# A change to a kernel

A Trainium2 kernel in Tile. Each change is traced through the code before it is run; then its result is given, and at the end why.

## The inputs

The reference program's inputs, by name, type and shape:

~~~text
L0_attn_hidden_states: float32 [8, 2048, 256]
L0_attn_W_in: float32 [256, 1288]
L0_attn_conv_w: float32 [768, 4]
L0_attn_conv_b: float32 [768]
L0_attn_dt_bias: float32 [8]
L0_attn_A_log: float32 [8]
L0_attn_D: float32 [8]
L0_attn_norm_w: float32 [512]
L0_attn_W_out: float32 [512, 256]
L0_ffn_gate_w: float32 [256, 8]
L0_ffn_gate_b: float32 [8]
L0_ffn_expert_w: float32 [8, 256, 256]
L0_ffn_expert_b: float32 [8, 256]
L0_c: float32 [8, 256]
L0_wmod: float32 [256, 1536]
~~~

## The kernel

This version passes the check below.

~~~python
import heapq
from contextlib import ExitStack
import concourse.bass as bass
import concourse.tile as tile
from concourse import mybir
from concourse.bass import ts
from concourse.masks import make_identity, make_upper_triangular
from concourse._compat import with_exitstack
F32 = mybir.dt.float32
AF = mybir.ActivationFunctionType
ALU = mybir.AluOpType
AX = mybir.AxisListType
P = 128
D_STATE = 128
D_CONV = 4
HEADDIM = 64
THRESHOLD = 0.1
EPS = 1e-5
GATE_MIN = 0.25
@with_exitstack
def kernel_body(
    ctx: ExitStack,
    tc: tile.TileContext,
    x: bass.AP,
    w_in: bass.AP,
    conv_w: bass.AP,
    conv_b: bass.AP,
    dt_bias: bass.AP,
    a_log: bass.AP,
    d_skip: bass.AP,
    norm_w: bass.AP,
    w_out: bass.AP,
    gate_w: bass.AP,
    gate_b: bass.AP,
    expert_w: bass.AP,
    expert_b: bass.AP,
    cond: bass.AP,
    wmod: bass.AP,
    out: bass.AP,
):
    nc = tc.nc
    B, L, DM = x.shape
    NPROJ = w_in.shape[1]
    DI = w_out.shape[0]
    NH = dt_bias.shape[0]
    NE = gate_w.shape[1]
    CD = conv_w.shape[0]
    KD = DM // P
    MI = DI // P
    MC = CD // P
    MB, MCC = MI, MI + 1
    T = 512
    NC = T // P
    NSB = L // T
    HALO = D_CONV - 1
    QD = P // NC
    assert NH <= QD and NH == 2 * MI and D_STATE == P and L % T == 0 and DI == NH * HEADDIM and DI <= 512 and CD == DI + 2 * P
    n_names = [0]
    def new(pool, shape, tag, bufs=None):
        n_names[0] += 1
        kw = {} if bufs is None else {"bufs": bufs}
        return pool.tile(shape, F32, tag=tag, name=f"{tag}_{n_names[0]}", **kw)
    const = ctx.enter_context(tc.tile_pool(name="const", bufs=1))
    psum = ctx.enter_context(tc.tile_pool(name="psum", bufs=1, space=bass.MemoryType.PSUM))
    BANKS = {"ex": 2, "pj": 2, "y": 1, "m": 3}
    def bank(use="m"):
        return new(psum, [P, 512], f"bank_{use}", bufs=BANKS[use])
    ident = new(const, [P, P], "ident")
    make_identity(nc, ident)
    upper = new(const, [P, P], "upper")
    make_upper_triangular(nc, upper, val=1.0, diag=True)
    ones = new(const, [P, P], "ones")
    nc.gpsimd.memset(ones, 1.0)
    neg_half = new(const, [P, NC], "neg_half")
    nc.gpsimd.memset(neg_half, -0.5)
    ctx.enter_context(tc.manual_schedule())
    io = ctx.enter_context(tc.tile_pool(name="io", bufs=4))
    mod_pp = new(const, [P, 4, KD, B], "mod_pp")
    ct = new(const, [P, KD, B], "ct")
    wgate = new(const, [P, KD, 2, DM], "wgate")
    with tc.tile_pool(name="setup", bufs=1) as setup:
        wpp = new(setup, [P, KD, 4, DM], "wpp")
        for n, part in enumerate((0, 1, 3, 4)):
            nc.sync.dma_start(
                out=wpp[:, :, n, :],
                in_=wmod[:, ts(part, DM)].rearrange("(k p) n -> p k n", p=P),
            )
        cond_sb = new(setup, [B, DM], "cond_sb")
        nc.scalar.dma_start(out=cond_sb, in_=cond)
        nc.scalar.activation(cond_sb, cond_sb, AF.Silu)
        for k in range(KD):
            ps = bank()
            nc.tensor.transpose(ps[:, :B], cond_sb[:, ts(k, P)], ident[:B, :B])
            nc.vector.tensor_copy(ct[:, k, :], ps[:, :B])
        for n in range(4):
            for d in range(KD):
                ps = bank()
                for k in range(KD):
                    nc.tensor.matmul(
                        ps[:, :B],
                        wpp[:, k, n, ts(d, P)],
                        ct[:, k, :],
                        start=(k == 0),
                        stop=(k == KD - 1),
                    )
                nc.vector.tensor_scalar(
                    mod_pp[:, n, d, :], ps[:, :B], float(n % 2), None, ALU.add
                )
    w_in_sb = new(const, [P, KD, NPROJ], "w_in_sb")
    nc.sync.dma_start(out=w_in_sb, in_=w_in.rearrange("(k p) n -> p k n", p=P))
    conv_w_sb = new(const, [P, MC, D_CONV], "conv_w_sb")
    conv_b_sb = new(const, [P, MC], "conv_b_sb")
    wo_n = new(const, [P, MI, DM], "wo_n")
    norm_sb = new(const, [P, MI], "norm_sb")
    gate_w_sb = new(const, [P, KD, QD], "gate_w_sb")
    nc.gpsimd.memset(gate_w_sb, 0.0)
    with nc.allow_non_contiguous_dma(reason="small vectors, a channel per partition"):
        nc.scalar.dma_start(out=conv_w_sb, in_=conv_w.rearrange("(m p) k -> p m k", p=P))
        nc.scalar.dma_start(out=conv_b_sb, in_=conv_b.rearrange("(m p) -> p m", p=P))
        nc.scalar.dma_start(out=norm_sb, in_=norm_w.rearrange("(m p) -> p m", p=P))
    with nc.allow_non_contiguous_dma(reason="a row of a few columns per partition"):
        nc.scalar.dma_start(
            out=gate_w_sb[:, :, :NE], in_=gate_w.rearrange("(k p) e -> p k e", p=P)
        )
    heads = {}
    t = new(const, [P, NE], "gate_b")
    nc.scalar.dma_start(out=t, in_=gate_b.partition_broadcast(P))
    heads["gate_b"] = t
    for name, v in (("dt_bias", dt_bias), ("a_log", a_log)):
        t = new(const, [P, 1], name)
        nc.gpsimd.memset(t, 0.0)
        for c in range(NC):
            nc.scalar.dma_start(out=t[c * QD : c * QD + NH, :], in_=v.unsqueeze(1))
        heads[name] = t
    d_ch = new(const, [P, MI], "d_ch")
    for q in range(2):
        nc.scalar.dma_start(
            out=d_ch[ts(q, HEADDIM), :],
            in_=d_skip.rearrange("(m q) -> q m", q=2)[q].partition_broadcast(HEADDIM),
        )
    for g, part in enumerate((2, 5)):
        nc.sync.dma_start(
            out=wgate[:, :, g, :],
            in_=wmod[:, ts(part, DM)].rearrange("(k p) n -> p k n", p=P),
        )
    nc.sync.dma_start(out=wo_n, in_=w_out.rearrange("(m p) o -> p m o", p=P))
    we_sb = new(const, [P, KD, NE, DM], "we_sb")
    for e in range(NE):
        nc.sync.dma_start(
            out=we_sb[:, :, e, :], in_=expert_w[e].rearrange("(k p) o -> p k o", p=P)
        )
    eb_sb = new(const, [P, DM], "eb_sb")
    for c in range(NC):
        nc.scalar.dma_start(out=eb_sb[c * QD : c * QD + NE, :], in_=expert_b)
    w_dt = new(const, [P, KD, QD], "w_dt")
    nc.gpsimd.memset(w_dt, 0.0)
    nc.gpsimd.tensor_copy(w_dt[:, :, :NH], w_in_sb[:, :, DI + CD : NPROJ])
    a_pos = new(const, [P, 1], "a_pos")
    nc.scalar.activation(a_pos, heads["a_log"], AF.Exp)
    for m in range(MI):
        nc.gpsimd.tensor_scalar(
            wo_n[:, m, :], wo_n[:, m, :], norm_sb[:, m : m + 1], None, ALU.mult
        )
    pb = ctx.enter_context(tc.tile_pool(name="per_batch", bufs=2))
    blk = ctx.enter_context(tc.tile_pool(name="block", bufs=2))
    chk = ctx.enter_context(tc.tile_pool(name="chunk", bufs=2))
    sml = ctx.enter_context(tc.tile_pool(name="small", bufs=2))
    dram = ctx.enter_context(tc.tile_pool(name="dram", bufs=2, space=bass.MemoryType.DRAM))
    events, clock, n_events = [], [0.0], [0]
    def at(time, stage):
        heapq.heappush(events, (time, n_events[0], stage))
        n_events[0] += 1
    def after(delay, stage):
        at(clock[0] + delay, stage)
    def run():
        while events:
            clock[0], _, stage = heapq.heappop(events)
            delay = next(stage, None)
            if delay is not None:
                after(delay, stage)
    taken, given = {use: [] for use in BANKS}, {}
    def take(use):
        mine = taken[use]
        while len(mine) >= BANKS[use] and clock[0] < given.get(
            mine[-BANKS[use]].tensor.name, 1e9
        ):
            yield 0.2
        mine.append(bank(use))
        return mine[-1]
    def give(ps):
        given[ps.tensor.name] = clock[0] + READ_TIME
    def until(d, *steps):
        while any(step not in d for step in steps):
            yield 0.2
    order = [(b, s) for b in range(B) for s in range(NSB)]
    info = [{} for _ in order]
    gated, carry = {}, {}
    def per_head(t):
        return t.unsqueeze(2).to_broadcast([P, NH, HEADDIM])
    def by_head(t):
        return t.rearrange("p (h d) -> p h d", d=HEADDIM)
    def over(t):
        return t.unsqueeze(2).to_broadcast([P, NC, NE])
    def fetch(n):
        b, s = order[n]
        info[n]["x"] = xt = new(io, [P, NC, DM], "xt")
        nc.sync.dma_start(out=xt, in_=x[b, ts(s, T), :].rearrange("(c p) d -> p c d", p=P))
        yield
    def batch_gates(b):
        rows = new(pb, [P, KD, P], "rows", bufs=1)
        nc.vector.tensor_copy(rows, ct[:, :, b : b + 1].to_broadcast([P, KD, P]))
        yield 1.0
        ps = yield from take("m")
        for k in range(KD):
            nc.tensor.matmul(
                ps, rows[:, k, :], wgate[:, k].rearrange("p g n -> p (g n)"),
                start=(k == 0), stop=(k == KD - 1),
            )
        yield 2.5
        sign = new(pb, [P, 2 * DM], "sign", bufs=1)
        gates = new(pb, [P, 2, DM], "gates")
        gf = gates.rearrange("p g n -> p (g n)")
        nc.vector.tensor_scalar(sign, ps, 0.0, 2.0, ALU.is_ge, ALU.mult)
        nc.vector.tensor_scalar(gf, ps, -1.0, None, ALU.mult)
        nc.vector.scalar_tensor_tensor(gf, ps, GATE_MIN, gf, ALU.max, ALU.max)
        nc.vector.scalar_tensor_tensor(gf, sign, -1.0, gf, ALU.add, ALU.mult)
        give(ps)
        yield 3.0
        wo = new(pb, [P, MI, DM], "wo")
        nc.gpsimd.tensor_mul(wo, wo_n, gates[:, 0:1, :].to_broadcast([P, MI, DM]))
        gated[b] = wo, gates[:, 1:2, :]
    def inv_sqrt(res, src, scale):
        n = res.shape[1]
        nc.gpsimd.tensor_scalar(res, src, scale, EPS, ALU.mult, ALU.add)
        nc.gpsimd.tensor_tensor(res, res, neg_half[:, :n], ALU.pow)
    def statistics(src, mv, c):
        stats = new(sml, [P, 6], "stats")
        nc.vector.bn_stats(stats, src[:, c, :])
        nc.vector.bn_aggr(mv[:, c, :], stats)
    def modulated(src, mv, b, half, keep):
        rstd = new(sml, [P, NC], "rstd")
        inv_sqrt(rstd, mv[:, :, 1], 1.0)
        yield 3.0
        shift = new(sml, [P, NC], "shift")
        nc.vector.scalar_tensor_tensor(shift, mv[:, :, 0], -1.0, rstd, ALU.mult, ALU.mult)
        yield 1.5
        xn = new(blk, [P, NC, DM], "xn", bufs=1)
        for c in range(NC):
            nc.scalar.activation(
                xn[:, c, :], src[:, c, :], AF.Identity,
                bias=shift[:, c : c + 1], scale=rstd[:, c : c + 1],
            )
            yield 0.6
        yield 6.0
        ht = new(blk, [P, KD, T], f"ht{half}", bufs=1 + half)
        for d in range(KD):
            ps = yield from take("m")
            for c in range(NC):
                nc.tensor.transpose(ps[:, ts(c, P)], xn[:, c, ts(d, P)], ident)
            yield 1.0
            nc.scalar.activation(
                ht[:, d, :], ps, AF.Identity,
                bias=mod_pp[:, 2 * half, d, b : b + 1],
                scale=mod_pp[:, 2 * half + 1, d, b : b + 1],
            )
            give(ps)
            yield 0.8
        keep["ht", half] = ht
    def first_norm(n):
        b, s = order[n]
        d = info[n]
        yield from until(d, "x")
        mv = new(sml, [P, NC, 2], "mv0")
        for c in range(NC):
            statistics(d["x"], mv, c)
            yield 0.6
        yield from modulated(d["x"], mv, b, 0, d)
    def conv(n, m, ps):
        acc = info[n]["xbc"][:, m, :]
        nc.scalar.activation(
            acc, ps, AF.Identity,
            bias=conv_b_sb[:, m : m + 1], scale=conv_w_sb[:, m, HALO : HALO + 1],
        )
        nc.scalar.copy(info[n]["halo"][:, m, :], ps[:, T - HALO :])
        yield 1.1
        for k in range(HALO):
            ahead = HALO - k
            nc.vector.scalar_tensor_tensor(
                acc[:, ahead:], ps[:, : T - ahead], conv_w_sb[:, m, k : k + 1], acc[:, ahead:],
                ALU.mult, ALU.add,
            )
            if k == HALO - 1:
                give(ps)
                info[n]["conv", m] = True
            yield 0.75
    def conv_ahead(n):
        if order[n][1] == 0:
            return
        halo = info[n - 1]["halo"]
        def taps(k):
            return conv_w_sb[:, :, k : k + 1].to_broadcast([P, MC, HALO - k])
        fix = info[n]["fix"] = new(blk, [P, MC, HALO], "fix")
        nc.gpsimd.tensor_mul(fix, halo, taps(0))
        for k in range(1, HALO):
            part = new(sml, [P, MC, HALO], "fix_part")[:, :, : HALO - k]
            nc.gpsimd.tensor_mul(part, halo[:, :, k:], taps(k))
            nc.gpsimd.tensor_add(fix[:, :, : HALO - k], fix[:, :, : HALO - k], part)
            yield 0.8
        info[n]["fixed"] = True
    def project_xbc(n):
        d = info[n]
        yield from until(d, ("ht", 0))
        ht = d["ht", 0]
        after(5.0, conv_ahead(n))
        d["halo"] = new(blk, [P, MC, HALO], "halo")
        d["xbc"] = new(blk, [P, MC, T], "xbc")
        for m in range(MC):
            ps = yield from take("pj")
            for k in range(KD):
                nc.tensor.matmul(
                    ps, w_in_sb[:, k, DI + m * P : DI + (m + 1) * P], ht[:, k, :],
                    start=(k == 0), stop=(k == KD - 1),
                )
            after(2.0, conv(n, m, ps))
            if m == 0:
                after(1.9, steps_of_time(n))
            yield XBC_STEP
    def silu_xbc(n):
        d = info[n]
        yield from until(d, *(("conv", m) for m in range(MC)))
        xbc = d["xbc"]
        if order[n][1] > 0:
            yield from until(d, "fixed")
            nc.vector.tensor_add(xbc[:, :, :HALO], xbc[:, :, :HALO], info[n]["fix"])
            yield 0.4
        for m in range(0, MC, 2):
            nc.scalar.activation(xbc[:, m : m + 2, :], xbc[:, m : m + 2, :], AF.Silu)
            yield 2.0
        d["xbc_silu"] = True
    def silu_z(n, m, ps):
        nc.scalar.activation(info[n]["zs"][:, m, :], ps, AF.Silu)
        info[n]["z_silu", m] = True
        give(ps)
        yield
    def project_z(n):
        d = info[n]
        yield from until(d, "xbc")
        ht = d["ht", 0]
        d["zs"] = new(blk, [P, MI, T], "zs")
        for m in range(MI):
            ps = yield from take("pj")
            for k in range(KD):
                nc.tensor.matmul(
                    ps, w_in_sb[:, k, ts(m, P)], ht[:, k, :],
                    start=(k == 0), stop=(k == KD - 1),
                )
            after(2.2, silu_z(n, m, ps))
            yield Z_STEP
    def steps_of_time(n):
        d = info[n]
        ht = d["ht", 0]
        dt_ps = yield from take("m")
        for k in range(KD):
            for c in range(NC):
                nc.tensor.matmul(
                    dt_ps[ts(c, QD), :P], w_dt[:, k, :], ht[:, k, ts(c, P)],
                    start=(k == 0), stop=(k == KD - 1), skip_group_check=True,
                )
        yield 1.0
        dtv = new(sml, [P, P], "dtv", bufs=1)
        e = new(sml, [P, P], "sp_e", bufs=1)
        u = new(sml, [P, P], "sp_u", bufs=1)
        ln = new(sml, [P, P], "sp_l", bufs=1)
        dt = new(sml, [P, P], "dt", bufs=1)
        nc.vector.tensor_scalar(dtv, dt_ps[:, :P], heads["dt_bias"], None, ALU.add)
        give(dt_ps)
        nc.vector.scalar_tensor_tensor(e, dtv, -1.0, dtv, ALU.mult, ALU.min)
        yield 0.6
        nc.scalar.activation(e, e, AF.Exp)
        yield 0.5
        nc.vector.tensor_scalar(u, e, 1.0, None, ALU.add)
        yield 0.3
        nc.scalar.activation(ln, u, AF.Ln)
        yield 1.8
        nc.vector.scalar_tensor_tensor(u, u, 1.0, e, ALU.subtract, ALU.subtract)
        nc.vector.scalar_tensor_tensor(dt, dtv, 0.0, ln, ALU.max, ALU.add)
        nc.vector.tensor_sub(dt, dt, u)
        cs = new(sml, [P, P], "cs", bufs=1)
        nc.vector.tensor_scalar(u, dt, a_pos, None, ALU.mult)
        nc.vector.tensor_tensor_scan(cs, ones, u, 0.0, ALU.mult, ALU.add)
        whole = new(sml, [P, 1], "whole")
        nc.vector.tensor_scalar(whole, cs[:, P - 1 : P], -1.0, None, ALU.mult)
        yield 4.0
        d["cs_d"] = new(dram, [P, P], "cs_d")
        nc.sync.dma_start(out=d["cs_d"], in_=cs)
        nc.scalar.activation(e, cs, AF.Exp, bias=whole)
        yield 4.0
        t_ps = yield from take("m")
        for i, t in enumerate((dt, cs, e)):
            nc.tensor.transpose(t_ps[:, ts(i, P)], t, ident)
        yield 1.0
        tok_major = d["tok"] = new(sml, [P, 3, NC, NH], "tok_major", bufs=3)
        turned = t_ps[:, : 3 * P].rearrange("p (n c q) -> p n c q", n=3, q=QD)
        for i, sign in enumerate((1.0, -1.0, 1.0)):
            nc.vector.tensor_scalar(
                tok_major[:, i], turned[:, i, :, :NH], sign, None, ALU.mult
            )
        give(t_ps)
    def spread(n, c):
        yield from until(info[n], "cs_d")
        wide = info[n]["wide", c] = new(chk, [P, 2, NH, P], "wide")
        nc.sync.dma_start(
            out=wide[:, 0], in_=info[n]["cs_d"][c * QD : c * QD + NH, :].partition_broadcast(P)
        )
        yield
    def within(n, c):
        d = info[n]
        yield from until(d, "tok", ("wide", c))
        xbc, tok_major, wide = d["xbc"], d["tok"], d["wide", c]
        tok = ts(c, P)
        bt, ct_ = xbc[:, MB, tok], xbc[:, MCC, tok]
        for h in range(NH):
            nc.scalar.activation(
                wide[:, 1, h, :], wide[:, 0, h, :], AF.Relu, bias=tok_major[:, 1, c, h : h + 1]
            )
            if h % 4 == 3:
                yield 1.6
        yield from until(d, "xbc_silu")
        x_ps = yield from take("m")
        for m in range(MI):
            nc.tensor.transpose(x_ps[:, ts(m, P)], xbc[:, m, tok], ident)
        b_ps = yield from take("m")
        nc.tensor.transpose(b_ps[:, :P], bt, ident)
        nc.tensor.matmul(b_ps[:, P : 2 * P], bt, ct_, start=True, stop=True)
        nc.scalar.activation(wide, wide, AF.Exp, scale=-1.0)
        yield 1.2
        xdt = new(chk, [P, DI], "xdt")
        nc.vector.tensor_tensor(
            by_head(xdt), by_head(x_ps[:, :DI]), per_head(tok_major[:, 0, c, :]), ALU.mult
        )
        sm = new(chk, [P, P], "sm")
        nc.vector.tensor_mul(sm, b_ps[:, P : 2 * P], upper)
        bm = new(chk, [P, P], "bm")
        nc.scalar.copy(bm, b_ps[:, :P])
        give(x_ps)
        give(b_ps)
        last = s_of(n) == NSB - 1 and c == NC - 1
        yield 1.0
        if not last:
            xdec = new(chk, [P, DI], "xdec", bufs=1)
            nc.gpsimd.tensor_tensor(
                by_head(xdec), by_head(xdt), per_head(tok_major[:, 2, c, :]), ALU.mult
            )
        yield 0.6
        up_to, w = wide[:, 0], wide[:, 1]
        nc.vector.tensor_tensor(w, w, sm[:, None, :].to_broadcast([P, NH, P]), ALU.mult)
        yield 1.8
        cw = new(chk, [P, NH, P], "cw")
        nc.gpsimd.tensor_tensor(cw, up_to, ct_[:, None, :].to_broadcast([P, NH, P]), ALU.mult)
        xd = new(chk, [P, MI, P], "xd", bufs=1)
        for m in range(MI):
            nc.scalar.activation(xd[:, m, :], xbc[:, m, tok], AF.Copy, scale=d_ch[:, m : m + 1])
        yield 2.0
        if c > 0:
            yield from until(d, ("state", c - 1))
        elif s_of(n) > 0:
            yield from until(info[n - 1], ("state", NC - 1))
        state = carry.get("state") if (s_of(n), c) != (0, 0) else None
        y_ps = yield from take("y")
        parts = [(xdt, w)] if state is None else [(xdt, w), (state, cw)]
        for i, (lhs, rhs) in enumerate(parts):
            for h in range(NH):
                m, q = divmod(h, 2)
                nc.tensor.matmul(
                    y_ps[ts(q, HEADDIM), ts(m, P)], lhs[:, ts(h, HEADDIM)], rhs[:, h, :],
                    start=(i == 0 and m == 0), stop=(i == len(parts) - 1),
                    skip_group_check=True,
                )
            if i < len(parts) - 1:
                yield 3.5
        if not last:
            st_ps = yield from take("m")
            nc.tensor.matmul(st_ps[:, :DI], bm, xdec, start=True, stop=True)
            behind = new(blk, [P, DI], "state", bufs=3)
            if state is not None:
                nc.gpsimd.tensor_tensor(
                    by_head(behind), by_head(state), per_head(up_to[:, :, P - 1]), ALU.mult
                )
            carry["state"] = behind
        d["state", c] = True
        yield from until(d, *(("z_silu", m) for m in range(MI)))
        yield 1.4
        y = y_ps.rearrange("p (m t) -> p m t", m=MI)
        g = d["zs"]
        nc.vector.tensor_tensor(y, y, xd, ALU.add)
        nc.vector.tensor_tensor(g[:, :, tok], y, g[:, :, tok], ALU.mult)
        give(y_ps)
        if not last:
            if state is None:
                nc.vector.tensor_copy(behind, st_ps[:, :DI])
            else:
                nc.vector.tensor_add(behind, st_ps[:, :DI], behind)
            give(st_ps)
        yield 1.8
        if c == 0:
            d["sqs"] = new(sml, [P, NC, P], "sqs", bufs=1)
        sq = new(chk, [P, MI, P], "sq", bufs=1)
        nc.scalar.activation(sq, g[:, :, tok], AF.Square)
        yield 0.8
        nc.gpsimd.tensor_add(sq[:, 0:2, :], sq[:, 0:2, :], sq[:, 2:4, :])
        nc.gpsimd.tensor_add(d["sqs"][:, c, :], sq[:, 0, :], sq[:, 1, :])
        d["y", c] = True
    def s_of(n):
        return order[n][1]
    def output(n):
        b, s = order[n]
        d = info[n]
        yield from until(d, *(("y", c) for c in range(NC)))
        wo = gated[b][0]
        s_ps = yield from take("m")
        for c in range(NC):
            nc.tensor.matmul(
                s_ps[:, c : c + 1], d["sqs"][:, c, :], ones[:, 0:1], start=True, stop=True
            )
        yield 1.2
        ms = new(sml, [P, NC], "ms")
        nc.vector.tensor_scalar(ms, s_ps[:, :NC], 1.0 / DI, None, ALU.mult)
        give(s_ps)
        yield 0.3
        rs = new(sml, [P, NC], "rs")
        inv_sqrt(rs, ms, 1.0)
        yield 1.0
        d["mv"] = new(sml, [P, NC, 2], "mv1")
        for c in range(NC):
            o_ps = yield from take("m")
            for m in range(MI):
                nc.tensor.matmul(
                    o_ps[:, :DM], d["zs"][:, m, ts(c, P)], wo[:, m, :],
                    start=(m == 0), stop=(m == MI - 1),
                )
            after(2.2, residual(n, c, o_ps, rs))
            yield OUT_STEP
    def residual(n, c, o_ps, rs):
        x1 = info[n]["x"]
        nc.vector.scalar_tensor_tensor(
            x1[:, c, :], o_ps[:, :DM], rs[:, c : c + 1], x1[:, c, :], ALU.mult, ALU.add
        )
        give(o_ps)
        statistics(x1, info[n]["mv"], c)
        info[n]["x1", c] = True
        yield
    def gate_weights(n):
        b, s = order[n]
        d = info[n]
        yield from until(d, *(("x1", c) for c in range(NC)))
        yield from modulated(d["x"], d["mv"], b, 1, d)
        ht = d["ht", 1]
        lg_ps = yield from take("m")
        for k in range(KD):
            for c in range(NC):
                nc.tensor.matmul(
                    lg_ps[ts(c, QD), :P], gate_w_sb[:, k, :], ht[:, k, ts(c, P)],
                    start=(k == 0), stop=(k == KD - 1), skip_group_check=True,
                )
        yield 1.2
        head = new(sml, [P, P], "head", bufs=1)
        nc.scalar.copy(head, lg_ps[:, :P])
        yield 1.5
        nc.tensor.transpose(lg_ps[:, P : 2 * P], head, ident)
        yield 1.0
        lg = new(sml, [P, NC, NE], "lg")
        red = new(sml, [P, NC], "red")
        wsum = new(sml, [P, NC], "wsum")
        nc.vector.tensor_add(
            lg,
            lg_ps[:, P : 2 * P].rearrange("p (c q) -> p c q", q=QD)[:, :, :NE],
            heads["gate_b"][:, None, :].to_broadcast([P, NC, NE]),
        )
        give(lg_ps)
        nc.vector.tensor_reduce(red, lg, AX.X, ALU.max)
        nc.vector.tensor_sub(lg, lg, over(red))
        yield 1.5
        nc.scalar.activation(lg, lg, AF.Exp)
        yield 1.2
        nc.vector.tensor_reduce(red, lg, AX.X, ALU.add)
        nc.vector.reciprocal(red, red)
        nc.vector.tensor_mul(lg, lg, over(red))
        wt = d["wt"] = new(sml, [P, NC, QD], "wt")
        nc.gpsimd.memset(wt[:, :, NE:], 0.0)
        w = wt[:, :, :NE]
        nc.vector.scalar_tensor_tensor(w, lg, THRESHOLD, lg, ALU.is_ge, ALU.mult)
        nc.vector.tensor_reduce(wsum, w, AX.X, ALU.add)
        nc.vector.scalar_tensor_tensor(wsum, wsum, 0.0, wsum, ALU.is_equal, ALU.add)
        nc.vector.reciprocal(wsum, wsum)
        nc.vector.tensor_mul(w, w, over(wsum))
        yield 4.0
        wt_ps = yield from take("m")
        nc.tensor.transpose(wt_ps[:, :P], wt.rearrange("p c q -> p (c q)"), ident)
        yield 1.0
        d["wtt"] = new(sml, [P, P], "wtt")
        nc.scalar.copy(d["wtt"], wt_ps[:, :P])
        give(wt_ps)
    def weighted(n, c, e, ps, res):
        wt = info[n]["wt"]
        per = 512 // DM
        for q in range(per):
            nc.vector.scalar_tensor_tensor(
                res, ps[:, ts(q, DM)], wt[:, c, e + q : e + q + 1], res, ALU.mult, ALU.add
            )
            if q == per - 1:
                give(ps)
            yield 0.5
        if e + per == NE:
            b, s = order[n]
            nc.gpsimd.tensor_mul(res, res, gated[b][1][:, 0, :])
            x1 = info[n]["x"]
            nc.gpsimd.tensor_add(x1[:, c, :], x1[:, c, :], res)
            if c == NC - 1:
                yield 1.5
                nc.sync.dma_start(
                    out=out[b, ts(s, T), :].rearrange("(c p) d -> p c d", p=P), in_=x1
                )
    def experts(n):
        d = info[n]
        yield from until(d, "wtt")
        ht, wtt = d["ht", 1], d["wtt"]
        per = 512 // DM
        for c in range(NC):
            rows = slice(c * QD, c * QD + NE)
            b_ps = yield from take("m")
            nc.tensor.matmul(b_ps[:, :DM], wtt[rows, :], eb_sb[rows, :], start=True, stop=True)
            yield 0.7
            res = new(chk, [P, DM], "res")
            nc.scalar.copy(res, b_ps[:, :DM])
            give(b_ps)
            for e in range(0, NE, per):
                ps = yield from take("ex")
                for k in range(KD):
                    nc.tensor.matmul(
                        ps, ht[:, k, ts(c, P)],
                        we_sb[:, k, e : e + per, :].rearrange("p e o -> p (e o)"),
                        start=(k == 0), stop=(k == KD - 1),
                    )
                after(2.2, weighted(n, c, e, ps, res))
                yield (PERIOD / NC - 0.7) / (NE // per)
    READ_TIME = 3.0
    PERIOD, XBC_STEP, Z_STEP, OUT_STEP = 70.0, 6.0, 3.5, 4.4
    STARTS = (
        (fetch, -20.0), (first_norm, -9.0), (project_xbc, 11.5), (project_z, 42.0),
        (silu_xbc, 47.5), (output, 128.0), (gate_weights, 151.0), (experts, 179.0),
    )
    for n in range(len(order)):
        start = n * PERIOD
        for stage, delay in STARTS:
            at(start + delay, stage(n))
        if order[n][1] == 0:
            at(start - 5.0, batch_gates(order[n][0]))
        for c in range(NC):
            at(start + c * PERIOD / NC + 44.0, spread(n, c))
            at(start + c * PERIOD / NC + 54.0, within(n, c))
    run()
_INS = [
    "L0_attn_hidden_states", "L0_attn_W_in", "L0_attn_conv_w", "L0_attn_conv_b",
    "L0_attn_dt_bias", "L0_attn_A_log", "L0_attn_D", "L0_attn_norm_w", "L0_attn_W_out",
    "L0_ffn_gate_w", "L0_ffn_gate_b", "L0_ffn_expert_w", "L0_ffn_expert_b", "L0_c", "L0_wmod",
]
def kernel(**inputs):
    import numpy as _np
    import concourse.bacc as _bacc
    import concourse.tile as _tile
    from concourse import mybir as _mybir
    from concourse.bass_utils import run_bass_kernel_spmd as _run
    nc = _bacc.Bacc("TRN2", target_bir_lowering=False, num_devices=1)
    arrays, args = {}, []
    for name in _INS:
        a = _np.ascontiguousarray(inputs[name])
        arrays[f"in_{name}_dram"] = a
        args.append(
            nc.dram_tensor(
                f"in_{name}_dram", a.shape, _mybir.dt.from_np(a.dtype), kind="ExternalInput"
            ).ap()
        )
    shape = inputs[_INS[0]].shape
    args.append(nc.dram_tensor("out_0_dram", shape, F32, kind="ExternalOutput").ap())
    with _tile.TileContext(nc) as tc:
        kernel_body(tc, *args)
    r = _run(nc, [arrays], core_ids=[0])
    return r.results[0]["out_0_dram"]
~~~

## The check

Each version is built for the chip and then run in the instruction-level simulator with its race detector on. The run must end, and the outputs must be finite and agree with the reference within bounds. A version can fail by a data race, a semaphore race, a deadlock, NaN or inf, wrong values, a read of memory that it has not written, or a refusal by the build. The simulator fills memory that was never written with NaN and refuses most reads of bytes that still belong to an earlier tile. Tile gives a tile its slot at its first write; tiles of one tag take their slots in the order in which the code first writes them, while other ready work may be reordered; a deadlock over slots is found when the kernel is built.

## Change 1, to the kernel above

~~~diff
--- before.py
+++ after.py
@@ -643,7 +643,7 @@
                     )
                 after(2.2, weighted(n, c, e, ps, res))
                 yield (PERIOD / NC - 0.7) / (NE // per)
-    READ_TIME = 3.0
+    READ_TIME = 4.0
     PERIOD, XBC_STEP, Z_STEP, OUT_STEP = 70.0, 6.0, 3.5, 4.4
     STARTS = (
         (fetch, -20.0), (first_norm, -9.0), (project_xbc, 11.5), (project_z, 42.0),
~~~

### Trace

1. One hunk: `READ_TIME = 3.0` becomes `4.0`. It feeds only `given[ps.tensor.name] = clock[0] + READ_TIME`, which `take` compares with the build-time clock. No shape, slot count, operand or index moves. Tags touched indirectly: banks ex 2, pj 2, y 1, m 3, and through emission order xn, ht0, xt, wide, res.

2. Can a bank be rewritten before its readers are emitted? Each `give` follows the last read in the text (`conv` at k=HALO-1, `weighted` at q=per-1, `residual` after its add), and each `take` is followed at once by a matmul or transpose. A later release stamp only postpones the next tile. The hardware ordering stays with Tile's dependencies, not with this constant. So the remaining question is emission order.

3. Shapes for hand running: the gate matmul fills a 512-column bank with 2*DM, so DM=256 and KD=2 fit; DI=512 gives NH=8, MI=4, MC=6. NE=8 is printed with the inputs.

4. pj: `project_xbc` takes at 11.5, 17.5, ..., 41.5. conv gives 4.6 later, free at +8.6, two steps are 12: no delay. z0 wants 42, bank m=4 frees at 40.1+4=44.1, so about 44.2; z1 about 50.1; z2 53.6; z3 57.1. The next `ht0` first write comes after 76, so the single ht0 slot has been fully read.

5. ex: take to give is 2.7, plus 4 is 6.7; pacing 16.8/4=4.2, two steps 8.4. y: about 4.9+4=8.9 against 17.5 per chunk. Neither throttles.

6. m is the contested tag. Can `take` spin for ever? `within` holds `x_ps` while doing `b_ps = yield from take("m")`. If two other stages took banks between these, b_ps would need mine[-3]=x_ps, whose `give` comes later: an endless poll. This has to be traced.

7. First trip: gates -4, half-0 6.3 and 8.1, dt 13.4, t 25.6, then within(0,0) x and b both at 57.2, st 63.8. within(0,1): x, b at 74.7; half-0 of n=1 at 76.3 and 79.9; dt 83.6; st 84.8; chunk 2 x, b at 92.2; chunk 3 at 109.7. Each pair is taken in one poll.

8. Middle: within(1,0) x, b 127.2; s 128; o0 132.5; o1 136.9; st 137.3; o2 141.3. At 144.7, x needs o1's bank (143.1) and b needs st's (142.7): both free. o3 then waits to 147.5, half-0 d0 to 149.9, d1 151.7.

9. Next period, experts shifted because `wtt` appears near 180.7 and its first b_ps waits to 185.0: later ones at 202.5, 220.0, 237.5. within(2,0) x, b at 197.2; o0 and expert 202.5; o1 206.9; st at latest 208.7, free 214.1; within(2,1) x, b at 214.7: free again, by 0.6. Later periods repeat these offsets.

10. With a batch start, the gate take at 206 pushes o1 and st to about 208.7, free at 214.9 and 214.1. Then b may wait 0.2 behind x, but half-0 arrives only at 216.3 and o3 at 217.5. Two intruders do not fit. With the batch boundary at n=2 the pair at 144.7 needs 143.1 and 144.1.

11. xn has one slot shared by both halves. Could half 1 write it before half 0's last transpose is emitted? n=3: d1 at 223.7, half 1 of n=1 writes at 225.5. Batch case: d1 about 225.5 to 225.7, while `gate_weights` waits for residual 3 and writes near 226.1. The margin is narrow but the order holds.

12. xt, four slots: the output DMA of n=0 is emitted near 255.5; `fetch(4)` is at 260. On the same sync queue the reverse order would block, but the order keeps. wide: chunk c's last read is about 13 after its start, the slot's reuse about 25 after. ht1, two slots, and res, two slots, are not overrun by a drift of a few units.

13. Later state: `until` guards y, tok, xbc_silu, fixed, x1 and wtt, and, together with the one y bank, state, so a delayed stage still finds its data written. The unguarded reads `info[n - 1]["halo"]` and `gated[b]` lie tens of units behind their writers.

14. Weighing: arithmetic and synchronisation are untouched. The riskiest place is the x_ps/b_ps pair in `within`, closed by the free times in steps 8 to 10; next is the xn slot. Both survive on the traced schedule, though margins under one unit leave some risk of a build-time hang. Forecast: passes.

Verdict before the run: it passes the check (chance of passing: 79 in 100).

### Result

The version deadlocked.

~~~text
DeadlockException: Deadlock detected!
Tile xt_710_3086 (needed by I-3087, InstDMACopy from kernel.py::207) is waiting for a slot of tag 'xt' of pool 'io' (bufs=4); all of that tag's slots are held by xt_164_742, xt_286_1265, xt_426_1862, xt_569_2487.
If the tiles on a line above must be live at the same time, raise bufs= for their tag or give some of them another tag.
  line 685, in kernel: with _tile.TileContext(nc) as tc:
~~~

## Trying a fix

A fetch finds all four `xt` slots held. The first number in a name is `n_names`: 33 names precede `fetch(0)`, whose tile would be `xt_34`, and counting the `new` calls of the stages makes `xt_164` block 2 and `xt_710` block 6. `fetch(6)` is emitted at 400. Block 2's last read, its output DMA in `weighted`, comes 70.5 after the first expert bias take; step 12's offsets put it near 395.5. `READ_TIME = 4.0` holds `m` banks longer and likely delayed it past 400. Both DMAs use the sync queue, so the fetch waits for a DMA queued behind it. A repair must let the fetch precede that DMA. A fifth slot does so by a whole period; moving `fetch` buys a few units only.

~~~diff
--- before.py
+++ after.py
@@ -75,5 +75,5 @@
     nc.gpsimd.memset(neg_half, -0.5)
     ctx.enter_context(tc.manual_schedule())
-    io = ctx.enter_context(tc.tile_pool(name="io", bufs=4))
+    io = ctx.enter_context(tc.tile_pool(name="io", bufs=5))
     mod_pp = new(const, [P, 4, KD, B], "mod_pp")
     ct = new(const, [P, KD, B], "ct")
~~~

With five slots, `fetch(n)` waits for the output of block n-5, emitted about 70 units earlier relative to it, so a drift of several units cannot reverse them. `READ_TIME` stays 4.0 and the emission order is unchanged. A slot costs 4 KiB per partition; the printed shapes with NE=8 total roughly 180 KiB, so it should fit. The remaining risk is a second reversed order, in `xn` or `wide`, that this message hid. Chance of passing: 86 in 100.

The patched version passed the check.

The run confirms that a fifth `xt` slot ends the deadlock with `READ_TIME = 4.0` kept and that no other fault was hidden; it measured no emission time, and the patched version was not run on a chip. The patch cures the fault for the check and gives up 4 KiB per partition. "A repair must let the fetch precede that DMA" is false: emitting `fetch` after that DMA, through its `STARTS` delay or an `until`, would also order them.

## Why change 1 failed

A tile that reuses a slot must have its first write emitted after the last reader of the tile it replaces, when both stand on one queue whose order `tc.manual_schedule()` fixes. In `STARTS`, `fetch` has a fixed time, and no `until` joins it to the DMA in `weighted`. Before the change only the margin at `READ_TIME = 3.0` kept the order; with five slots the reader belongs to a block one `PERIOD` older.

On a chip. The build stops while the instructions are being ordered, so no program exists and nothing reaches a chip.

The trace in hindsight. Step 12 found the right place and closed it on one block: "the output DMA of n=0 is emitted near 255.5; `fetch(4)` is at 260". Its conclusion that "the order keeps" is false for block 2, whose slot `fetch(6)` reuses. The margin it had for n=0 is 4.5, and step 9 had already put the first expert bias take at 185.0, though `experts` is queued at 179.0.

Step 9's "Later periods repeat these offsets" was assumed, not traced. While n=0 runs its output, no experts of an earlier block compete for bank m. Later blocks meet them in the same period, and a batch start adds `batch_gates`. Following blocks 1, 2 and 3 to their own output DMA would have tested the 4.5.

Step 13 listed the guards and missed that `fetch` has none. Step 14 ranked the `x_ps`/`b_ps` pair and the `xn` slot as the riskiest and left out `xt`, although step 12 had stated that the reverse order would block. The patched version widens exactly that place.

To carry over. When a constant paces a build-time emission schedule, compare, in the crowded later periods as well as the first, the emission of each tile's last reader with the fixed-time first write that reuses its slot, above all where no `until` joins them.
